# A change to a kernel

A Trainium2 kernel in raw Bass. Each change is traced through the code before it is run; then its result is given, and at the end why.

## The kernel

This version passes the check below. Parts that the changes do not touch are left out, as marked.

~~~python
from contextlib import ExitStack
import numpy as np
import concourse.bass as bass
from concourse import mybir
F32 = mybir.dt.float32
F32R = mybir.dt.float32r
BF16 = mybir.dt.bfloat16
ALU = mybir.AluOpType
ACT = mybir.ActivationFunctionType
AX = mybir.AxisListType
P = 128
NF4 = np.array([-1.0, -0.6961928009986877, -0.5250730514526367, -0.39491748809814453,
# ... lines 13 to 16 left out
BOUNDS = (NF4[:-1] + NF4[1:]) * np.float32(0.5)
LEVELS = len(BOUNDS)
QBLOCK = 64
EPS = 1e-5
TINY = 1.2e-38
STEEP = float(2.0 ** 64)
# ... lines 23 to 25 left out
def layer_kernel(nc, x, wq, bq, wk, bk, wv, bv, w1, w2, w3, out):
    B, S, E = x.shape
    T = B * S
    KC = E // P
    H, D = 32, 16
    HID = w1.shape[0]
    NJ = -(-HID // P)
    HLAST = HID - (NJ - 1) * P
    Q4 = 4
    BK, TB = 512, 256
    NBK, NHB = T // BK, T // TB
    TI, GI = TB // Q4, 16
    NG = TI // GI
    GG = NHB * NG
    DV = D + 1
    MV = Q4 * DV
# ... lines 42 to 44 left out
    TS = TB + 16
    GROUPS = [range(0, 4), range(4, 8), range(8, NJ)]
    NJG = 4
    STEPS = [(g, b, j) for g in range(len(GROUPS)) for b in range(NBK) for j in GROUPS[g]]
    NS = len(STEPS)
    BLOCK_OF = [g * NBK + b for g, b, _ in STEPS]
    LAST_STEP = [max(s for s in range(NS) if BLOCK_OF[s] == n) for n in range(3 * NBK)]
    FIRST_STEP = [min(s for s in range(NS) if BLOCK_OF[s] == n) for n in range(3 * NBK)]
    def rows_of(j):
        return HLAST if j == NJ - 1 else P
    UNITS = []
    for g, js in enumerate(GROUPS):
        UNITS += [("w", g, j) for j in js] + [("t", g, t) for t in range(2)]
    NU = len(UNITS)
    NU0 = len(GROUPS[0]) + 2
    def valid(g):
        return min(HID, P * (GROUPS[g][-1] + 1)) - P * GROUPS[g][0]
    def even_width(g):
        return -(-valid(g) // QBLOCK) * QBLOCK
    def odd_width(g):
        return -(-(valid(g) + QBLOCK // 2) // QBLOCK) * QBLOCK
    def width(u):
        kind, g, _ = UNITS[u]
        return 2 * E if kind == "w" else even_width(g) + odd_width(g)
    def parts_of(u):
        kind, _, j = UNITS[u]
        return rows_of(j) if kind == "w" else P
# ... lines 72 to 90 stand in the diff
            TURNS += [("w", 1, c) for c in range(KC)] + [("w", 2, c) for c in range(KC)]
# ... lines 92 to 125 stand in the diff
    HIGH = {key: n for n, key in enumerate(k for k in TURNS if k[0] != "ct")}
    with ExitStack() as both, ExitStack() as proj, ExitStack() as att:
        def sb(name, shape, dt, stack=both):
            return stack.enter_context(nc.sbuf_tensor(name, shape, dt))
        def sem(name):
            return both.enter_context(nc.semaphore(name))
        def bank(name, n):
            return both.enter_context(nc.psum_tensor(name, [P, n, 512], F32))
        ident = sb("ident", [P, P], F32)
        bias = sb("bias", [P, 3, KC], F32)
# ... lines 136 to 142 left out
        crec = sb("crec", [P, 2, 7 * Q4], F32)
        smax = sb("smax", [P, 2, GI], F32)
        nf_max = sb("nf_max", [P, 2, NBMAX], F32)
        nf_den = sb("nf_den", [P, NBMAX], F32)
# ... lines 147 to 163 stand in the diff
        stacks = (st_0, st_1)
        ctx = sb("ctx", [MV, H, P], F32, att)
        prob = sb("prob", [P, 2, GI, H], F32, att)
# ... lines 167 to 181 stand in the diff
        ps_p = bank("ps_p", 4)
        s_ident = sem("s_ident")
        s_const = sem("s_const")
        s_vzero = sem("s_vzero")
        s_pad = sem("s_pad")
        s_x = [sem(f"s_xin{b}") for b in range(NBK)]
        s_w = [sem(f"s_win{i}") for i in range(3)]
        s_bias = sem("s_bias")
        s_tr = sem("s_tr")
        s_th = sem("s_th")
        s_tl = sem("s_tl")
        s_proj = sem("s_proj")
        s_qh = sem("s_qh")
        s_qr = sem("s_qr")
# ... lines 196 to 206 stand in the diff
        s_exp = sem("s_exp")
        s_probT = sem("s_probT")
        s_pv = sem("s_pv")
        s_ctx = sem("s_ctx")
        s_crec = sem("s_crec")
        s_y = sem("s_y")
# ... lines 213 to 222 left out
        s_nrec = sem("s_nrec")
        s_nnorm = sem("s_nnorm")
# ... lines 225 to 230 stand in the diff
        s_silu = sem("s_silu")
        s_hid = sem("s_hid")
# ... lines 233 to 235 left out
        s_sum = sem("s_sum")
# ... lines 237 to 244 left out
        def wait(eng, s, value):
            if value > 0:
                eng.wait_ge(s, value)
# ... lines 248 to 258 stand in the diff
        def slot_of(i, part):
            return part if i == 0 else 2 - part
        def psum_free(eng, tau):
            b, k = divmod(tau, 3 * KC)
            if k < 2 * KC:
                eng.wait_ge(s_qr, 2 * KC * b + k + 1)
            else:
                eng.wait_ge(s_vev, KC * b + k - 2 * KC + 1)
        def down_over(eng, step):
            n = BLOCK_OF[step]
            if step == LAST_STEP[n]:
                eng.wait_ge(s_sum, Q4 * (n + 1))
            else:
# ... lines 272 to 283 stand in the diff
            kind, u, s = key
            kind, g, k = UNITS[u]
            src = turn_bank(("f", u, s))
            if kind == "w":
                jj, rows = k - GROUPS[g][0], rows_of(k)
                src = src.rearrange("p (c h) -> p c h", c=KC)[:, :, 0:rows]
                return src, [t[:, s, :, jj * P:jj * P + rows] for t in f1[g % 2]]
            js = GROUPS[g][2 * s:2 * s + 2]
            rows, n = rows_of(js[-1]), len(js)
            src = src.rearrange("h (j r p) -> h j r p", j=2, r=2)[0:rows, 0:n]
            dst = [t[0:rows, 2 * s:2 * s + n, TB * k:TB * k + TB].rearrange("h j (p r) -> h j r p", r=2)
                   for t in f3[g % 2]]
            if n == 1:
                src, dst = src[:, 0], [d[:, 0] for d in dst]
            return src, dst
        def cols(b, e=None):
            return slice(Q4 * b, Q4 * b + Q4)
        block = both.enter_context(nc.Block())
        @block.sync
        def _(sp):
            loaded = [0]
            def load_x(b):
                for e in range(2):
# ... lines 307 to 318 stand in the diff
                    return
                loaded[0] += 1
                kind, g, k = UNITS[u]
                wait(sp, s_ny, LEVELS * (u - 1))
                if kind == "w":
                    for w in range(2):
                        sp.dma_start(nf_w[0:parts_of(u), u % 2, E * w:E * w + E],
                                     (w1, w2)[w][P * k:P * k + parts_of(u), :]).then_inc(s_nld[u % 2], 16)
                else:
                    rows = w3_pairs[P * k:P * k + P]
                    first, n, odd = P * GROUPS[g][0], even_width(g), odd_width(g)
                    sp.dma_start(nf_w[:, u % 2, 0:n], rows[:, first:first + n]).then_inc(s_nld[u % 2], 16)
                    first += HID - QBLOCK // 2
                    sp.dma_start(nf_w[:, u % 2, n:n + odd], rows[:, first:first + odd]).then_inc(s_nld[u % 2], 16)
            def levels(n, state=[0]):
# ... lines 334 to 339 stand in the diff
                for first, n in runs:
                    sp.dma_start(stack[row:row + D * n].rearrange("r h t -> r (h t)"),
                                 qk_d[i, hb, first * E:(first + n) * E].rearrange("(r h) t -> r (h t)", h=H)
                                 ).then_inc(s_ld, 16)
# ... lines 344 to 362 stand in the diff
            for tau in range(3 * KC * NBK + 1):
                b, k = divmod(tau - 1, 3 * KC)
                if tau and k < 2 * KC:
                    i, m = divmod(k, KC)
                    n = 2 * KC * b + k
# ... lines 368 to 386 stand in the diff
            sp.wait_ge(s_vzero, 1 + Q4)
            load_v(0)
            load_stack(0, 1)
# ... lines 390 to 405 stand in the diff
                    sp.dma_start(x1_d[b, :, :, c], x1_st[:, c % 2].bitcast(F32)).then_inc(s_stx[c % 2], 16)
            def load_x1(n):
                if n == 0:
                    sp.wait_ge(s_score, GG)
                elif n == 1:
                    sp.wait_ge(s_tr, TURN[("ct", NBK - 1, len(HEADS) - 1)] + 1)
                else:
                    sp.wait_ge(s_up, LAST_STEP[n - 2] + 1)
                x1_stored(sp, n % NBK)
                sp.dma_start(x1_hl[n % 2][:].bitcast(F32), x1_d[n % NBK]).then_inc(s_ldx[n % 2], 16)
            def store_out(b, q):
                sp.wait_ge(s_o, Q4 * b + q + 1)
                for e in range(2):
                    t0 = BK * b + TB * e + TI * q
                    sp.dma_start(of[t0:t0 + TI, :], part[TI * e:TI * e + TI, Q4 * b + q]).then_inc(s_out, 16)
            load_x1(0)
# ... lines 422 to 428 stand in the diff
                        sp.wait_ge(s_tl, TURN[key] + 1)
                        sp.dma_start(x1_d[bb, :, :, c], x1_st[:, c % 2].bitcast(F32)).then_inc(s_stx[c % 2], 16)
# ... lines 431 to 438 left out
            sp.wait_ge(s_out, 16 * 2 * Q4 * NBK)
        @block.gpsimd
        def _(pool):
            pool.memset(qk_p[:, :, :, BK:], 0.0).then_inc(s_pad, 1)
            pool.memset(ident[:], 0.0).then_inc(s_ident, 1)
            pool.wait_ge(s_ident, 1)
            pool.affine_select(out=ident[:], in_=ident[:], compare_op=ALU.not_equal, fill=1.0, base=0,
                               pattern=[[-1, P]], channel_multiplier=1).then_inc(s_ident, 1)
            for i in range(LEVELS):
# ... lines 448 to 457 stand in the diff
                pool.tensor_tensor(rstd[:], ve[:], half_neg[:], ALU.pow).then_inc(s_rstd, 1)
            for n in range(Q4 * NBK):
                q = n % Q4
                pool.wait_ge(s_ve2, n + 1)
                wait(pool, s_o, n - Q4 + 1)
                pool.tensor_tensor(rstd[:, q:q + 1], ve[:, q:q + 1], half_neg[:, 0:1], ALU.pow).then_inc(s_rstd2, 1)
        @block.scalar
        def _(act):
            level = [0]
            def steep(n):
                for at in range(level[0], min(level[0] + n, LEVELS * NU)):
# ... lines 469 to 473 left out
                    act.activation(nf_y[0:p, at % NY, 0:w], nf_w[0:p, u % 2, 0:w], ACT.Identity,
                                   bias=bound_b[0:p, i:i + 1], scale=STEEP).then_inc(s_ny, 1)
                level[0] = min(level[0] + n, LEVELS * NU)
            def high(key):
                act.wait_ge(s_tr, TURN[key] + 1)
                kind, k, c = key
                if kind == "w":
                    dst, src = w_hl[k][:, 0, c], turn_bank(key)
                elif kind == "x":
                    if k >= 2:
                        act.wait_ge(s_proj, 3 * KC * (k - 1))
                    dst, src = x_hl[k % 2][:, 0, c], turn_bank(key)
                elif kind == "xt":
                    wait(act, s_stx[c % 2], 16 * (2 * k + c // 2))
                    dst, src = x1_st[:, c % 2, 0], turn_bank(key)
                else:
                    src, dst = turn_shape(key)
                    dst = dst[0]
                    g = UNITS[k][1]
                    if g == 0:
                        act.wait_ge(s_score, GG)
                    elif g == 1:
                        x1_stored(act, NBK - 1)
                    else:
                        down_over(act, NBK * NJG - 1)
                act.activation(dst, src, ACT.Copy).then_inc(s_th, 1)
            def part_high(n):
                b, k = divmod(n, 2 * KC)
# ... lines 502 to 520 stand in the diff
                act.activation(prob[:, G % 2], prob[:, G % 2], ACT.Exp, scale=1.0 / float(np.sqrt(np.float32(D)))
                               ).then_inc(s_exp, 1)
            def context(G):
                hb, g = divmod(G, NG)
                b, e = divmod(hb, 2)
                act.wait_ge(s_pv, G + 1)
                if e == 0 and g == 0 and b:
# ... lines 528 to 534 stand in the diff
                for q in range(Q4):
                    t = part[:, Q4 * b + q]
                    act.activation(t, t, ACT.Identity, bias=nmr[:, q:q + 1], scale=rstd[:, q:q + 1]
                                   ).then_inc(s_x1, 1)
            def norm_2(b, q):
# ... lines 540 to 550 stand in the diff
                i, m = divmod(k, KC)
                if b == 0 and i < 2:
                    high(("w", i + 1, m))
# ... lines 554 to 560 left out
                else:
                    if m == 0:
                        part_middle(2 * KC * b + 2 * KC - 1)
# ... lines 564 to 584 stand in the diff
                g, b, j = STEPS[s]
                rows = rows_of(j)
                act.wait_ge(s_gate, s + 1)
                if s == 0:
                    act.wait_ge(s_y, len(HEADS) * NBK)
                wait(act, s_hl, s - 1)
                act.activation(silu[0:rows, s % 2], ps_s[0:rows, 0], ACT.Silu).then_inc(s_silu, 1)
# ... lines 592 to 605 left out
        def _(pe):
# ... lines 607 to 610 left out
            def turn(key):
                n = TURN[key]
                wait(pe, s_tl, n - 1)
                kind, k, c = key
                dst = turn_bank(key)
                if kind == "w":
                    pe.wait_ge(s_w[k], 16 * Q4)
                    for m in range(KC):
                        t = pe.transpose(dst[:, m * P:(m + 1) * P], wst[:, k % 2, m, c * P:(c + 1) * P], ident[:])
                elif kind == "x":
                    pe.wait_ge(s_x[k], 32)
                    for q in range(Q4):
                        t = pe.transpose(dst.rearrange("p (e q i) -> p e q i", e=2, q=Q4)[:, :, q],
                                         part[:, Q4 * k + q, c * P:(c + 1) * P], ident[:])
                elif kind == "ct":
                    pe.wait_ge(s_ctx, 2 * NG * (k + 1))
                    for a, h in enumerate(HEADS[c]):
                        t = pe.transpose(dst[:, a * MV:(a + 1) * MV], ctx[:, h], ident[0:MV, 0:MV])
                elif kind == "xt":
                    pe.wait_ge(s_x1, Q4 * (k + 1))
                    for q in range(Q4):
# ... lines 632 to 651 stand in the diff
                i, m = divmod(k, KC)
                if tau >= 3:
                    psum_free(pe, tau - 3)
                if k == 0:
                    pe.wait_ge(s_th, HIGH[("x", b, KC - 1)] + 1)
                    pe.wait_ge(s_tl, TURN[("x", b, KC - 1)] + 1)
                if b == 0 and m == 0:
                    pe.wait_ge(s_th, HIGH[("w", i, KC - 1)] + 1)
                    pe.wait_ge(s_tl, TURN[("w", i, KC - 1)] + 1)
# ... lines 661 to 665 left out
            def scores(G):
                hb, g = divmod(G, NG)
                if g == 0:
                    pe.wait_ge(s_ldq[hb % 2], 16 * 3 * (hb // 2 + 1))
                    pe.wait_ge(s_ldk[hb % 2], 16 * 3 * (hb // 2 + 1))
                wait(pe, s_ssub, G - 1)
                q_st, k_st = stacks[hb % 2]
                for i in range(GI):
                    for q in range(Q4):
                        s = q * TI + g * GI + i
                        t = pe.matmul(ps_s[32 * q:32 * q + 32, G % 2, i * H:(i + 1) * H],
                                      q_st[:, :, s], k_st[:, :, s], start=True, stop=True)
# ... lines 678 to 691 stand in the diff
                g, b, j = STEPS[s]
                n, jj, rows = BLOCK_OF[s], j - GROUPS[g][0], rows_of(j)
                if s == FIRST_STEP[n]:
                    pe.wait_ge(s_ldx[n % 2], 16 * (n // 2 + 1))
                if b == 0:
                    last = ("f", UNITS.index(("w", g, j)), 1)
                    pe.wait_ge(s_th, HIGH[last] + 1)
                    pe.wait_ge(s_tl, TURN[last] + 1)
# ... lines 700 to 709 left out
            def down(s):
                g, b, j = STEPS[s]
                n, jj, rows = BLOCK_OF[s], j - GROUPS[g][0], rows_of(j)
# ... lines 713 to 735 left out
            for tau in range(3 * KC * NBK):
                b, k = divmod(tau, 3 * KC)
                i, m = divmod(k, KC)
                if b == 0 and i < 2:
                    turn(("w", i + 1, m))
                elif b + 1 < NBK and i == 2:
                    turn(("x", b + 1, m))
# ... lines 743 to 751 stand in the diff
                    turn(key)
            values(GG - 2)
            for key in TAIL_1:
# ... lines 755 to 770 left out
        def _(dve):
# ... lines 772 to 782 left out
            def reciprocal(u):
                p, nb = parts_of(u), width(u) // QBLOCK
                dve.wait_ge(s_nden, u + 1)
                dve.reciprocal(nf_rec[0:p, 0:nb], nf_den[0:p, 0:nb]).then_inc(s_nrec, 1)
            def normalise(u):
                p, w = parts_of(u), width(u)
                dve.wait_ge(s_nrec, u + 1)
                v = blocks(nf_w[0:p, u % 2, 0:w])
                dve.tensor_tensor(v, v, nf_rec[0:p, 0:w // QBLOCK].unsqueeze(2).to_broadcast(
                    [p, w // QBLOCK, QBLOCK]), ALU.mult).then_inc(s_nnorm, 1)
# ... lines 793 to 799 stand in the diff
            def lift(n):
# ... lines 801 to 811 stand in the diff
                        dve.wait_ge(s_nacc, at)
                        dve.scalar_tensor_tensor(out=acc, in0=y, scalar=float(NF4[i + 1]), in1=acc,
# ... lines 814 to 819 left out
            def low(key):
                dve.wait_ge(s_th, HIGH[key] + 1)
                kind, k, c = key
                src = turn_bank(key)
# ... lines 824 to 831 left out
                dve.tensor_tensor(lo, src, hi.bitcast(F32), ALU.subtract).then_inc(s_tl, 1)
            def part_rest(n):
                b, k = divmod(n, 2 * KC)
# ... lines 835 to 846 stand in the diff
            def highest(G):
                dve.wait_ge(s_score, G + 1)
# ... lines 849 to 853 left out
            def swap(G):
                dve.wait_ge(s_exp, G + 1)
# ... lines 856 to 876 stand in the diff
                    dve.bn_stats(st6[:, q], part[:, Q4 * b + q]).then_inc(s_bn, 1)
                for q in range(Q4):
                    dve.wait_ge(s_bn, Q4 * b + q + 1)
                    dve.bn_aggr(mv[:, q], st6[:, q]).then_inc(s_mv, 1)
                dve.wait_ge(s_mv, Q4 * (b + 1))
                dve.tensor_scalar(ve[:], mv[:, :, 1], EPS, None, ALU.add).then_inc(s_ve, 1)
            def mean_shift(b):
                dve.wait_ge(s_rstd, b + 1)
                dve.scalar_tensor_tensor(out=nmr[:], in0=mv[:, :, 0], scalar=-1.0, in1=rstd[:],
                                         op0=ALU.mult, op1=ALU.mult).then_inc(s_nmr, 1)
# ... lines 887 to 908 left out
            for G in range(GG):
                highest(G)
                if G:
                    swap(G - 1)
                else:
# ... lines 914 to 932 stand in the diff
            mean_shift(NBK - 1)
            for key in TAIL_3[2:]:
                low(key)
            def drain(n):
                b = n % NBK
                for q in range(Q4):
                    dve.wait_ge(s_sum, Q4 * n + q + 1)
                    t = part[:, Q4 * b + q]
                    dve.tensor_tensor(t, ps_p[:, q], t, ALU.add).then_inc(s_drain, 1)
# ... lines 942 to 956 left out
            for s in range(NS):
                g, b, j = STEPS[s]
                n, rows = BLOCK_OF[s], rows_of(j)
# ... lines 960 to 975 left out
def kernel(**inputs):
# ... lines 977 to 980 left out
    for name in _INS:
        a = np.ascontiguousarray(inputs[name])
        arrays[f"in_{name}"] = a
        args.append(nc.dram_tensor(f"in_{name}", a.shape, mybir.dt.from_np(a.dtype), kind="ExternalInput").ap())
    shape = inputs["L0_attn_hidden_states"].shape
    args.append(nc.dram_tensor("out_0", shape, F32, kind="ExternalOutput").ap())
# ... lines 987 to 989 left out
~~~

## The check

Each version is built for the chip and then run in the instruction-level simulator with its race detector on. The run must end, and the outputs must be finite and agree with the reference within bounds. A version can fail by a data race, a semaphore race, a deadlock, NaN or inf, wrong values, a read of memory that it has not written, or a refusal by the build. The simulator fills memory that was never written with NaN and refuses most reads of bytes that still belong to an earlier tile. The race detector takes semaphore waits and drains, with what follows from them, as order. Queue order serves between TensorE's matmuls and transposes, except in the row-tile case below; on another engine it does not order a compute instruction's write after an earlier compute instruction's read, whatever the distance. It also counts as data races, when nothing orders them, two engines on one PSUM bank and 32-partition quadrant, reads included; two matmuls from different row tiles of one tiling mode into one bank and quadrant; and two Pool instructions in which different Q7 cores both read or both write the same 16 partitions, the cores being counted from each operand's start partition. A wait on an engine's compute instruction covers its earlier compute instructions. Most reads of SBUF or PSUM bytes last written under another tensor's name are refused, padding included.

## Change 1, to the kernel above

~~~diff
--- before.py
+++ after.py
@@ -72,19 +72,21 @@
     WMAX = max(width(u) for u in range(NU))
     NBMAX = WMAX // QBLOCK
     NY = 3
+    NQK, NV, NPV = 6, 4, 4
+    TV = TI + 8
     xf = x.rearrange("b s e -> (b s) e")
     of = out.rearrange("b s e -> (b s) e")
     w3_pairs = w3.rearrange("(r two) h -> r (two h)", two=2)
     qk_d = nc.dram_tensor("qk_parts", [2, NHB, 3 * E, TS], BF16, kind="Internal").ap()
     v_d = nc.dram_tensor("v_blocks", [NHB, E, TB], F32, kind="Internal").ap()
+    dq_d = nc.dram_tensor("dequantised", [NU, P, WMAX], F32, kind="Internal").ap()
     x1_d = nc.dram_tensor("x1_parts", [NBK, P, 2, KC, BK], F32, kind="Internal").ap()
-    LV_P = [1, 1, 1, 1, 1, 1, 1, 1, 1, 2, 1, 2] * NBK
-    LV_P[:4] = [0] * 4
+    LV_P = [1, 1, 1, 1, 1, 1, 1, 1, 1, 2, 2, 2] * NBK
+    LV_P[:4] = [0, 1, 1, 1]
     LV_A = [2] * GG
-    LV_F = [(2, 2)] * (8 * NJG) + [(0, 0)] * (NS - 8 * NJG)
-    LV_F[:2] = [(0, 2)] * 2
-    LV_F[2] = (0, 4)
-    LV_F[4:20] = [(2, 3)] * 16
+    for b in range(NBK - 1):
+        LV_A[8 * b + 10:8 * b + 13] = [1, 1, 1]
+    LV_F = [(2, 3)] * (8 * NJG) + [(0, 0)] * (NS - 8 * NJG)
     TURNS = [("w", 0, c) for c in range(KC)] + [("x", 0, c) for c in range(KC)]
     for b in range(NBK):
         if b == 0:
@@ -92,34 +94,43 @@
         if b + 1 < NBK:
             TURNS += [("x", b + 1, c) for c in range(KC)]
     HEADS = [range(0, 7), range(7, 14), range(14, 21), range(21, 28), range(28, 32)]
-    CT_AT = {8 * b + 10: b for b in range(NBK - 1)}
-    XT_AT = {8 * b + 13 + k: [("xt", b, 2 * k), ("xt", b, 2 * k + 1)] for b in range(NBK - 1) for k in range(2)}
+    CT_AT, XT_AT, MOMENTS_AT, NORM_AT, F_AT = {}, {}, {}, {}, {}
+    for b in range(NBK - 1):
+        for k in range(len(HEADS)):
+            CT_AT.setdefault(8 * b + 10 + k // 2, []).append(("ct", b, k))
+        MOMENTS_AT[8 * b + 12] = b
+        NORM_AT[8 * b + 13] = b
+        for c in range(KC):
+            XT_AT.setdefault(8 * b + 14 + c // 2, []).append(("xt", b, c))
+    LATE = {8 * b + 8 + k: 8 * b + 13 for b in range(NBK - 1) for k in range(2)}
+    CONTEXT_AT = {}
     for G in range(GG):
-        if G in CT_AT:
-            TURNS += [("ct", CT_AT[G], k) for k in range(len(HEADS))]
-        TURNS += XT_AT.get(G, [])
-    TAIL_1 = [("f", 0, s) for s in range(2)]
-    TAIL_2 = [("f", u, s) for u in range(1, 3) for s in range(2)]
-    TAIL_3 = [("f", u, s) for u in range(3, NU0) for s in range(2)]
+        CONTEXT_AT.setdefault(max(G + 3, LATE.get(G, 0)), []).append(G)
+    for G in range(GG):
+        TURNS += CT_AT.get(G, []) + XT_AT.get(G, [])
+    T_UNITS = [u for u in range(NU0) if UNITS[u][0] == "t"]
+    W_UNITS = [u for u in range(NU0) if UNITS[u][0] == "w"]
+    TAIL_1 = [("f", u, s) for u in T_UNITS for s in range(2)]
+    TAIL_2 = [("f", u, s) for u in W_UNITS[:1] for s in range(2)]
+    TAIL_3 = [("f", u, s) for u in W_UNITS[1:] for s in range(2)]
     TURNS += TAIL_1 + TAIL_2 + [("ct", NBK - 1, k) for k in range(len(HEADS))] + TAIL_3
     F_TURNS = {0: [("xt", NBK - 1, 0), ("xt", NBK - 1, 1)], 1: [("xt", NBK - 1, 2), ("xt", NBK - 1, 3)]}
     done = 0
-    finished = {}
+    finished = []
     for at, n in enumerate(LV_P + LV_A + [sum(p) for p in LV_F]):
         done += n
         while len(finished) < NU and done >= LEVELS * (len(finished) + 1):
-            finished[len(finished)] = at - len(LV_P) - len(LV_A)
-    for u in range(len(finished), NU):
-        finished[u] = 8 * NJG
+            finished.append(at - len(LV_P) - len(LV_A))
+    assert len(finished) == NU and finished[NU0 - 1] < -4
+    RELOAD_AT = {}
     at = 2
     for u in range(NU0, NU):
         g = UNITS[u][1]
-        at = max(at, finished[u] + 1, (g - 2) * NBK * NJG + NBK * NJG + 1 if g == 2 else 0)
-        for s in range(2):
-            if len(F_TURNS.get(at, [])) >= 2:
-                at += 1
-            F_TURNS.setdefault(at, []).append(("f", u, s))
-    assert done >= LEVELS * NU
+        at = max(at, finished[u] + 2, NBK * NJG + 2 if g == 2 else 0)
+        if len(F_TURNS.get(at, [])) >= 2:
+            at += 1
+        F_TURNS[at] = [("f", u, s) for s in range(2)]
+        RELOAD_AT.setdefault(max(finished[u] + 1, 0 if g == 1 else NBK * NJG + 1), []).append(u)
     for s in range(NS):
         TURNS += F_TURNS.get(s, [])
     TURN = {key: n for n, key in enumerate(TURNS)}
@@ -147,17 +158,16 @@
         nf_rec = sb("nf_rec", [P, NBMAX], F32)
         part = sb("part", [P, T // P, E], F32)
         nf_w = sb("nf_w", [P, 2, WMAX], F32)
-        nf_acc = sb("nf_acc", [P, 2, WMAX], F32)
+        nf_acc = sb("nf_acc", [P, WMAX], F32)
+        nf_st = sb("nf_st", [P, WMAX], F32)
         nf_y = sb("nf_y", [P, NY, WMAX], F32)
         w_hl = [sb(f"w_hl{i}", [P, 2, KC, E], F32R, proj) for i in range(3)]
         x_hl = [sb(f"x_hl{i}", [P, 2, KC, BK], F32R, proj) for i in range(2)]
-        qk_p = sb("qk_p", [P, 3, 3, BK + TS - TB], BF16, proj)
+        qk_p = sb("qk_p", [P, NQK, 3, BK + TS - TB], BF16, proj)
         qk_r = sb("qk_r", [P, 3, BK], F32, proj)
-        v_t = sb("v_t", [P, 2, BK], F32, proj)
-        gap = sb("gap", [P, 256], F32, proj)
+        v_t = sb("v_t", [P, NV, BK], F32, proj)
+        room = sb("room", [P, 2200], F32, proj)
         wst = sb("wst", [P, 2, KC, E], F32, proj)
-        gap2 = sb("gap2", [P, 640], F32, proj)
-        dq0 = sb("dq0", [P, 2 * E * len(GROUPS[0]) + 2 * (even_width(0) + odd_width(0))], F32, proj)
         proj.close()
         st_0 = [sb(n, [KS, H, TS], BF16, att) for n in ("q_st0", "k_st0")]
         st_1 = [sb(n, [KS, H, TS], BF16, att) for n in ("q_st1", "k_st1")]
@@ -167,15 +177,22 @@
         probT = sb("probT", [P, 2, GI, H], F32, att)
         y_tmp = sb("y_tmp", [P, 7 * Q4 * D], F32, att)
         x1_st = sb("x1_st", [P, 2, 2, BK], F32R, att)
-        v_bd = sb("v_bd", [P, MV, TI], F32, att)
+        v_bd_1 = sb("v_bd_1", [P, MV, TV], F32, att)
+        v_bd_0 = sb("v_bd_0", [P, MV, TV], F32, att)
+        v_bd = (v_bd_0, v_bd_1)
         att.close()
-        f1_a = [sb(n, [P, 2, KC, NJG * P], F32R) for n in ("f1_ha", "f1_la")]
-        f3_a = [sb(n, [P, NJG, E], F32R) for n in ("f3_ha", "f3_la")]
+        f1_la = sb("f1_la", [P, 2, KC, NJG * P], F32R)
+        f3_la = sb("f3_la", [P, NJG, E], F32R)
+        f3_ha = sb("f3_ha", [P, NJG, E], F32R)
+        f1_ha = sb("f1_ha", [P, 2, KC, NJG * P], F32R)
         x1_hl = [sb(f"x1_hl{i}", [P, 2, KC, BK], F32R) for i in range(2)]
         hid_hl = sb("hid_hl", [P, 2, 2, BK], F32R)
         silu = sb("silu", [P, 2, BK], F32)
-        f1_b = [sb(n, [P, 2, KC, NJG * P], F32R) for n in ("f1_hb", "f1_lb")]
-        f3_b = [sb(n, [P, NJG, E], F32R) for n in ("f3_hb", "f3_lb")]
+        f1_hb = sb("f1_hb", [P, 2, KC, NJG * P], F32R)
+        f1_lb = sb("f1_lb", [P, 2, KC, NJG * P], F32R)
+        f3_lb = sb("f3_lb", [P, NJG, E], F32R)
+        f3_hb = sb("f3_hb", [P, NJG, E], F32R)
+        f1_a, f3_a, f1_b, f3_b = (f1_ha, f1_la), (f3_ha, f3_la), (f1_hb, f1_lb), (f3_hb, f3_lb)
         f1, f3 = (f1_a, f1_b), (f3_a, f3_b)
         ps_t = bank("ps_t", 2)
         ps_s = bank("ps_s", 2)
@@ -196,11 +213,11 @@
         s_qm = sem("s_qm")
         s_ql = sem("s_ql")
         s_vev = sem("s_vev")
-        s_stq = [sem(f"s_stq{i}") for i in range(3)]
-        s_stv = [sem(f"s_stv{i}") for i in range(2)]
+        s_stq = [sem(f"s_stq{i}") for i in range(NQK)]
+        s_stv = [sem(f"s_stv{i}") for i in range(NV)]
         s_ldq = [sem(f"s_ldq{i}") for i in range(2)]
         s_ldk = [sem(f"s_ldk{i}") for i in range(2)]
-        s_ldv = sem("s_ldv")
+        s_ldv = [sem(f"s_ldv{i}") for i in range(2)]
         s_score = sem("s_score")
         s_smax = sem("s_smax")
         s_ssub = sem("s_ssub")
@@ -225,6 +242,8 @@
         s_ny = sem("s_ny")
         s_nacc = sem("s_nacc")
         s_dq = sem("s_dq")
+        s_dst = sem("s_dst")
+        s_rld = [sem(f"s_rld{u}") for u in range(NU)]
         s_ldx = [sem(f"s_ldx{i}") for i in range(2)]
         s_gate = sem("s_gate")
         s_up = sem("s_up")
@@ -248,11 +267,11 @@
         def of_slot(n, slot, slots):
             return (n - slot + slots - 1) // slots
         def parts_stored(eng, tiles):
-            for r in range(3):
-                wait(eng, s_stq[r], 32 * of_slot(tiles, r, 3))
+            for r in range(NQK):
+                wait(eng, s_stq[r], 32 * of_slot(tiles, r, NQK))
         def values_stored(eng, tiles):
-            for r in range(2):
-                wait(eng, s_stv[r], 16 * of_slot(tiles, r, 2))
+            for r in range(NV):
+                wait(eng, s_stv[r], 16 * of_slot(tiles, r, NV))
         def x1_stored(eng, b):
             for r in range(2):
                 eng.wait_ge(s_stx[r], 16 * 2 * (b + 1))
@@ -272,12 +291,6 @@
                 eng.wait_ge(s_down, step + 1 - n)
         def blocks(t):
             return t.rearrange("p (b k) -> p b k", k=QBLOCK)
-        def dequantised(u):
-            kind, g, k = UNITS[u]
-            if u >= NU0:
-                return nf_acc[0:parts_of(u), u % 2, 0:width(u)]
-            at = 2 * E * k if kind == "w" else 2 * E * len(GROUPS[0]) + width(u) * k
-            return dq0[:, at:at + width(u)]
         def turn_bank(key):
             return ps_t[:, TURN[key] % 2]
         def turn_shape(key):
@@ -307,12 +320,6 @@
                     sp.dma_start(part[TI * e:TI * e + TI, cols(b)],
                                  xf[BK * b + TB * e:BK * b + TB * e + TB, :].rearrange("(q i) f -> i q f", q=Q4)
                                  ).then_inc(s_x[b], 16)
-            def load_w(i):
-                if i == 2:
-                    sp.wait_ge(s_tr, TURN[("w", 0, KC - 1)] + 1)
-                w = (wq, wk, wv)[i].rearrange("(h m q) e -> q h m e", m=KC, q=Q4)
-                for q in range(Q4):
-                    sp.dma_start(wst[32 * q:32 * q + 32, i % 2], w[q]).then_inc(s_w[i], 16)
             def load_unit():
                 u = loaded[0]
                 if u == NU:
@@ -334,6 +341,32 @@
                 state[0] += n
                 while loaded[0] < NU and state[0] >= LEVELS * (loaded[0] - 1):
                     load_unit()
+            def store_unit(u):
+                sp.wait_ge(s_dq, u + 1)
+                sp.dma_start(dq_d[u, 0:parts_of(u), 0:width(u)], nf_st[0:parts_of(u), 0:width(u)]).then_inc(s_dst, 16)
+            stored = [0]
+            def store_units(slot):
+                while stored[0] < NU and finished[stored[0]] < slot:
+                    store_unit(stored[0])
+                    stored[0] += 1
+            def reload(u):
+                kind, g, k = UNITS[u]
+                sp.wait_ge(s_dst, 16 * (u + 1))
+                if kind == "w":
+                    at = P * (k - GROUPS[g][0])
+                    for w in range(2):
+                        sp.dma_start(f1[g % 2][1][0:parts_of(u), w, :, at:at + P].bitcast(F32),
+                                     dq_d[u, 0:parts_of(u), E * w:E * w + E].rearrange("p (c k) -> p c k", c=KC)
+                                     ).then_inc(s_rld[u], 16)
+                else:
+                    for r, first in enumerate((0, even_width(g) + QBLOCK // 2)):
+                        home = f3[g % 2][1][:, :, TB * k + P * r:TB * k + P * r + P].bitcast(F32)
+                        whole = valid(g) // P
+                        sp.dma_start(home[:, 0:whole], dq_d[u, :, first:first + P * whole].rearrange(
+                            "p (j h) -> p j h", h=P)).then_inc(s_rld[u], 16)
+                        if valid(g) % P:
+                            sp.dma_start(home[:, whole, 0:valid(g) % P],
+                                         dq_d[u, :, first + P * whole:first + valid(g)]).then_inc(s_rld[u], 16)
             def load_stack(i, hb):
                 stack, runs, s_ld = stacks[hb % 2][i], (Q_RUNS, K_RUNS)[i], (s_ldq, s_ldk)[i][hb % 2]
                 row = 0
@@ -344,19 +377,16 @@
                     row += D * n
             def load_v(hb):
                 for q in range(Q4):
-                    sp.dma_start(v_bd[32 * q:32 * q + 32, DV * q:DV * q + D],
+                    sp.dma_start(v_bd[hb % 2][32 * q:32 * q + 32, DV * q:DV * q + D, 0:TI],
                                  v_d[hb].rearrange("(d t) s -> t d s", d=D)[:, :, TI * q:TI * q + TI]
-                                 ).then_inc(s_ldv, 16)
+                                 ).then_inc(s_ldv[hb % 2], 16)
             load_x(0)
-            load_w(0)
             load_unit()
-            load_w(1)
             for i, v in enumerate((bq, bk, bv)):
                 for q in range(Q4):
                     sp.dma_start(bias[32 * q:32 * q + 32, i, :], v.rearrange("(h m q) -> q h m", m=KC, q=Q4)[q],
                                  allow_slow_non_contiguous=True).then_inc(s_bias, 16)
             load_unit()
-            load_w(2)
             for b in range(1, NBK):
                 load_x(b)
             sp.wait_ge(s_pad, 1)
@@ -368,19 +398,19 @@
                     sp.wait_ge(s_ql, n + 1)
                     for e in range(2):
                         sp.dma_start(qk_d[i, 2 * b + e].rearrange("(a f) t -> f a t", a=3)[P * m:P * m + P],
-                                     qk_p[:, n % 3, :, TB * e:TB * e + TS]).then_inc(s_stq[n % 3], 16)
+                                     qk_p[:, n % NQK, :, TB * e:TB * e + TS]).then_inc(s_stq[n % NQK], 16)
                 elif tau:
                     m = k - 2 * KC
                     n = KC * b + m
                     sp.wait_ge(s_vev, n + 1)
                     sp.dma_start(v_d[2 * b:2 * b + 2, P * m:P * m + P].rearrange("e f t -> f e t"),
-                                 v_t[:, n % 2].rearrange("p (e t) -> p e t", e=2)).then_inc(s_stv[n % 2], 16)
+                                 v_t[:, n % NV].rearrange("p (e t) -> p e t", e=2)).then_inc(s_stv[n % NV], 16)
+                store_units(tau - len(LV_P) - len(LV_A))
                 if tau < len(LV_P):
                     levels(LV_P[tau])
-                if tau == 3 * KC * NBK - 4:
-                    sp.wait_ge(s_proj, tau)
-                    parts_stored(sp, 2 * KC)
-                    load_stack(0, 0)
+            sp.wait_ge(s_proj, 3 * KC * NBK - KC)
+            parts_stored(sp, 2 * KC)
+            load_stack(0, 0)
             sp.wait_ge(s_proj, 3 * KC * NBK)
             load_stack(1, 0)
             values_stored(sp, KC)
@@ -390,16 +420,24 @@
             load_stack(1, 1)
             for G in range(GG):
                 hb, g = divmod(G, NG)
+                store_units(G - len(LV_A))
                 levels(LV_A[G])
-                if g == 1 and hb:
-                    sp.wait_ge(s_pv, NG * hb)
-                    values_stored(sp, KC * (hb // 2 + 1))
-                    load_v(hb)
+                if g == 1 and hb + 1 < NHB:
+                    if hb:
+                        sp.wait_ge(s_pv, NG * hb)
+                    else:
+                        sp.wait_ge(s_vzero, 2 + 2 * Q4)
+                    values_stored(sp, KC * ((hb + 1) // 2 + 1))
+                    load_v(hb + 1)
                 if g == 3 and hb + 2 < NHB:
                     sp.wait_ge(s_score, NG * hb + NG)
                     parts_stored(sp, 2 * KC * ((hb + 2) // 2 + 1))
                     load_stack(0, hb + 2)
                     load_stack(1, hb + 2)
+                if G == GG - NG:
+                    sp.wait_ge(s_score, GG - NG)
+                    for u in T_UNITS + W_UNITS:
+                        reload(u)
                 for key in XT_AT.get(G, []):
                     _, b, c = key
                     sp.wait_ge(s_tl, TURN[key] + 1)
@@ -422,7 +460,14 @@
             load_x1(1)
             for s in range(NS):
                 g, b, j = STEPS[s]
+                store_units(s)
                 levels(sum(LV_F[s]))
+                if s == 0:
+                    sp.wait_ge(s_pv, GG)
+                if s == NBK * NJG + 1:
+                    sp.wait_ge(s_sum, Q4 * NBK)
+                for u in RELOAD_AT.get(s, []):
+                    reload(u)
                 for key in F_TURNS.get(s, []):
                     if key[0] == "xt":
                         _, bb, c = key
@@ -448,10 +493,15 @@
                 pool.memset(bound_b[:, i:i + 1], -level_bound(i) * STEEP).then_inc(s_const, 1)
             pool.memset(half_neg[:], -0.5).then_inc(s_const, 1)
             pool.wait_ge(s_tr, TURN[("w", 2, KC - 1)] + 1)
-            pool.memset(v_bd[:], 0.0).then_inc(s_vzero, 1)
-            pool.wait_ge(s_vzero, 1)
-            for q in range(Q4):
-                pool.memset(v_bd[32 * q:32 * q + 32, DV * q + D], 1.0).then_inc(s_vzero, 1)
+            for slot in range(2):
+                if slot:
+                    pool.wait_ge(s_ql, 2 * KC * NBK)
+                    parts_stored(pool, 2 * KC * NBK)
+                    values_stored(pool, KC * NBK)
+                pool.memset(v_bd[slot][:], 0.0).then_inc(s_vzero, 1)
+                pool.wait_ge(s_vzero, (1 + Q4) * slot + 1)
+                for q in range(Q4):
+                    pool.memset(v_bd[slot][32 * q:32 * q + 32, DV * q + D], 1.0).then_inc(s_vzero, 1)
             for b in range(NBK):
                 pool.wait_ge(s_ve, b + 1)
                 pool.wait_ge(s_const, LEVELS + 1)
@@ -502,19 +552,19 @@
                 i, m = divmod(k, KC)
                 tau = 3 * KC * b + k
                 act.wait_ge(s_proj, tau + 1)
-                wait(act, s_stq[n % 3], 32 * (n // 3))
-                act.activation(qk_p[:, n % 3, slot_of(i, 0), 0:BK], ps_p[:, tau % 3], ACT.Identity,
+                wait(act, s_stq[n % NQK], 32 * (n // NQK))
+                act.activation(qk_p[:, n % NQK, slot_of(i, 0), 0:BK], ps_p[:, tau % 3], ACT.Identity,
                                bias=bias[:, i, m:m + 1]).then_inc(s_qh, 1)
             def part_middle(n):
                 i = n % (2 * KC) // KC
                 act.wait_ge(s_qr, n + 1)
-                act.activation(qk_p[:, n % 3, slot_of(i, 1), 0:BK], qk_r[:, n % 3], ACT.Copy).then_inc(s_qm, 1)
+                act.activation(qk_p[:, n % NQK, slot_of(i, 1), 0:BK], qk_r[:, n % 3], ACT.Copy).then_inc(s_qm, 1)
             def value(n):
                 b, m = divmod(n, KC)
                 tau = 3 * KC * b + 2 * KC + m
                 act.wait_ge(s_proj, tau + 1)
-                wait(act, s_stv[n % 2], 16 * (n // 2))
-                act.activation(v_t[:, n % 2], ps_p[:, tau % 3], ACT.Identity, bias=bias[:, 2, m:m + 1]
+                wait(act, s_stv[n % NV], 16 * (n // NV))
+                act.activation(v_t[:, n % NV], ps_p[:, tau % 3], ACT.Identity, bias=bias[:, 2, m:m + 1]
                                ).then_inc(s_vev, 1)
             def exp(G):
                 act.wait_ge(s_ssub, G + 1)
@@ -528,7 +578,7 @@
                     act.wait_ge(s_tr, TURN[("ct", b - 1, len(HEADS) - 1)] + 1)
                 at = TI * e + GI * g
                 act.activation(ctx[:, :, at:at + GI],
-                               ps_p[0:MV, (3, 0)[G % 2]].rearrange("p (i h) -> p h i", h=H), ACT.Copy
+                               ps_p[0:MV, (G + 3) % NPV].rearrange("p (i h) -> p h i", h=H), ACT.Copy
                                ).then_inc(s_ctx, 1)
             def norm_1(b):
                 act.wait_ge(s_nmr, b + 1)
@@ -540,11 +590,18 @@
                 act.wait_ge(s_nmr2, Q4 * b + q + 1)
                 t = part[:, Q4 * b + q]
                 act.activation(t, t, ACT.Identity, bias=nmr[:, q:q + 1], scale=rstd[:, q:q + 1]).then_inc(s_o, 1)
-            act.wait_ge(s_const, LEVELS + 1)
+            def load_w(i):
+                w = (wq, wk, wv)[i].rearrange("(h m q) e -> q h m e", m=KC, q=Q4)
+                for q in range(Q4):
+                    act.dma_start(wst[32 * q:32 * q + 32, i % 2], w[q]).then_inc(s_w[i], 16)
+            load_w(0)
+            load_w(1)
             for c in range(KC):
                 high(("w", 0, c))
+            load_w(2)
             for c in range(KC):
                 high(("x", 0, c))
+            act.wait_ge(s_const, LEVELS + 1)
             act.wait_ge(s_bias, 16 * 3 * Q4)
             for tau in range(3 * KC * NBK):
                 b, k = divmod(tau, 3 * KC)
@@ -564,21 +621,23 @@
                     value(KC * b + m)
                 steep(LV_P[tau])
             for G in range(GG):
-                if G >= 3:
-                    context(G - 3)
+                for at in CONTEXT_AT.get(G, []):
+                    context(at)
                 steep(LV_A[G] // 2)
                 exp(G)
                 for key in XT_AT.get(G, []):
                     high(key)
-                if G - 1 in CT_AT:
-                    norm_1(CT_AT[G - 1])
+                if G in NORM_AT:
+                    norm_1(NORM_AT[G])
                 steep(LV_A[G] - LV_A[G] // 2)
             context(GG - 3)
-            high(TAIL_1[0])
+            for key in TAIL_1:
+                high(key)
             context(GG - 2)
-            high(TAIL_1[1])
+            for key in TAIL_2:
+                high(key)
             context(GG - 1)
-            for key in TAIL_2 + TAIL_3:
+            for key in TAIL_3:
                 high(key)
             norm_1(NBK - 1)
             for s in range(NS):
@@ -632,20 +691,19 @@
                         t = pe.transpose(dst[:, q * P:(q + 1) * P], part[:, Q4 * k + q, c * P:(c + 1) * P], ident[:])
                 else:
                     u, s = k, c
-                    pe.wait_ge(s_dq, u + 1)
-                    src = dequantised(u)
                     kind, g, k = UNITS[u]
+                    pe.wait_ge(s_rld[u], 64 if kind == "t" and valid(g) % P else 32)
                     if kind == "w":
-                        rows = rows_of(k)
+                        rows, jj = rows_of(k), k - GROUPS[g][0]
+                        src = f1[g % 2][1][0:rows, s, :, jj * P:jj * P + P].bitcast(F32)
                         for c in range(KC):
-                            t = pe.transpose(dst[:, c * P:c * P + rows],
-                                             src[:, E * s + P * c:E * s + P * c + P], ident[0:rows, 0:rows])
+                            t = pe.transpose(dst[:, c * P:c * P + rows], src[:, c], ident[0:rows, 0:rows])
                     else:
                         for a, j in enumerate(GROUPS[g][2 * s:2 * s + 2]):
-                            for r, first in enumerate((0, even_width(g) + QBLOCK // 2)):
-                                first += P * (2 * s + a)
+                            src = f3[g % 2][1][:, 2 * s + a, TB * k:TB * k + TB].bitcast(F32)
+                            for r in range(2):
                                 t = pe.transpose(dst[0:rows_of(j), TB * a + P * r:TB * a + P * r + P],
-                                                 src[:, first:first + rows_of(j)], ident[:])
+                                                 src[:, P * r:P * r + rows_of(j)], ident[:])
                 t.then_inc(s_tr, 1)
             def project(tau):
                 b, k = divmod(tau, 3 * KC)
@@ -678,14 +736,14 @@
                 t.then_inc(s_score, 1)
             def values(G):
                 hb, g = divmod(G, NG)
-                if G == 1:
+                if G == 0:
                     pe.wait_ge(s_vev, KC * NBK)
                 if g == 0:
-                    pe.wait_ge(s_ldv, 16 * Q4 * (hb + 1))
+                    pe.wait_ge(s_ldv[hb % 2], 16 * Q4 * (hb // 2 + 1))
                 pe.wait_ge(s_probT, G + 1)
-                wait(pe, s_ctx, G - 1)
+                wait(pe, s_ctx, G - NPV + 1)
                 for i in range(GI):
-                    t = pe.matmul(ps_p[0:MV, (3, 0)[G % 2], i * H:(i + 1) * H], v_bd[:, :, g * GI + i],
+                    t = pe.matmul(ps_p[0:MV, (G + 3) % NPV, i * H:(i + 1) * H], v_bd[hb % 2][:, :, g * GI + i],
                                   probT[:, G % 2, i], start=True, stop=True)
                 t.then_inc(s_pv, 1)
             def gate_up(s):
@@ -743,9 +801,8 @@
                 project(tau)
             for G in range(GG):
                 scores(G)
-                if G in CT_AT:
-                    for k in range(len(HEADS)):
-                        turn(("ct", CT_AT[G], k))
+                for key in CT_AT.get(G, []):
+                    turn(key)
                 if G >= 2:
                     values(G - 2)
                 for key in XT_AT.get(G, []):
@@ -793,7 +850,8 @@
             def scale(u):
                 p, w = parts_of(u), width(u)
                 dve.wait_ge(s_nacc, LEVELS * (u + 1))
-                dve.tensor_tensor(blocks(dequantised(u)), blocks(nf_acc[0:p, u % 2, 0:w]),
+                wait(dve, s_dst, 16 * u)
+                dve.tensor_tensor(blocks(nf_st[0:p, 0:w]), blocks(nf_acc[0:p, 0:w]),
                                   nf_max[0:p, u % 2, 0:w // QBLOCK].unsqueeze(2).to_broadcast(
                                       [p, w // QBLOCK, QBLOCK]), ALU.mult).then_inc(s_dq, 1)
             BEFORE = {9: biggest, 10: denominator, 11: reciprocal, 12: normalise}
@@ -801,11 +859,10 @@
                 for at in range(level[0], min(level[0] + n, LEVELS * NU)):
                     u, i = divmod(at, LEVELS)
                     p, w = parts_of(u), width(u)
-                    acc, y = nf_acc[0:p, u % 2, 0:w], nf_y[0:p, at % NY, 0:w]
+                    acc, y = nf_acc[0:p, 0:w], nf_y[0:p, at % NY, 0:w]
                     dve.wait_ge(s_ny, at + 1)
                     if i == 0:
-                        if u - 2 >= NU0:
-                            dve.wait_ge(s_tr, TURN[("f", u - 2, 1)] + 1)
+                        wait(dve, s_dq, u)
                         dve.tensor_scalar(acc, y, float(NF4[1]), float(NF4[0]), ALU.min, ALU.max
                                           ).then_inc(s_nacc, 1)
                     else:
@@ -835,12 +892,12 @@
                 i, m = divmod(k, KC)
                 dve.wait_ge(s_qh, n + 1)
                 dve.scalar_tensor_tensor(out=qk_r[:, n % 3], in0=ps_p[:, (3 * KC * b + k) % 3],
-                                         scalar=bias[:, i, m:m + 1], in1=qk_p[:, n % 3, slot_of(i, 0), 0:BK],
+                                         scalar=bias[:, i, m:m + 1], in1=qk_p[:, n % NQK, slot_of(i, 0), 0:BK],
                                          op0=ALU.add, op1=ALU.subtract).then_inc(s_qr, 1)
             def part_low(n):
                 i = n % (2 * KC) // KC
                 dve.wait_ge(s_qm, n + 1)
-                dve.tensor_tensor(qk_p[:, n % 3, slot_of(i, 2), 0:BK], qk_r[:, n % 3], qk_p[:, n % 3, slot_of(i, 1), 0:BK],
+                dve.tensor_tensor(qk_p[:, n % NQK, slot_of(i, 2), 0:BK], qk_r[:, n % 3], qk_p[:, n % NQK, slot_of(i, 1), 0:BK],
                                   ALU.subtract).then_inc(s_ql, 1)
             def scores_of(G):
                 return ps_s[:, G % 2].rearrange("p (i t) -> p i t", t=H)
@@ -856,21 +913,21 @@
                 wait(dve, s_pv, G - 1)
                 dve.transpose(probT[:, G % 2].rearrange("p i h -> p (i h)"),
                               prob[:, G % 2].rearrange("p i h -> p (i h)")).then_inc(s_probT, 1)
-            def add_context(b):
-                for k, hs in enumerate(HEADS):
-                    key = ("ct", b, k)
-                    n, h = len(HEADS) * b + k, len(hs)
-                    dve.wait_ge(s_tr, TURN[key] + 1)
-                    src = turn_bank(key)[:, 0:h * MV].rearrange("p (h q d) -> p h q d", q=Q4, d=DV)
-                    rec = crec[:, k % 2, 0:h * Q4].rearrange("p (h q) -> p h q", q=Q4)
-                    dve.reciprocal(rec, src[:, :, :, D]).then_inc(s_crec, 1)
-                    dve.wait_ge(s_crec, n + 1)
-                    tmp = y_tmp[:, 0:h * Q4 * D].rearrange("p (h q d) -> p h q d", q=Q4, d=D)
-                    dve.tensor_tensor(tmp, src[:, :, :, 0:D], rec.unsqueeze(3).to_broadcast([P, h, Q4, D]), ALU.mult
-                                      ).then_inc(s_tl, 1)
-                    dve.wait_ge(s_tl, TURN[key] + 1)
-                    y = part[:, cols(b), D * hs[0]:D * (hs[-1] + 1)].rearrange("p q (h d) -> p h q d", d=D)
-                    dve.tensor_tensor(y, y, tmp, ALU.add).then_inc(s_y, 1)
+            def add_context(key):
+                _, b, k = key
+                hs = HEADS[k]
+                n, h = len(HEADS) * b + k, len(hs)
+                dve.wait_ge(s_tr, TURN[key] + 1)
+                src = turn_bank(key)[:, 0:h * MV].rearrange("p (h q d) -> p h q d", q=Q4, d=DV)
+                rec = crec[:, k % 2, 0:h * Q4].rearrange("p (h q) -> p h q", q=Q4)
+                dve.reciprocal(rec, src[:, :, :, D]).then_inc(s_crec, 1)
+                dve.wait_ge(s_crec, n + 1)
+                tmp = y_tmp[:, 0:h * Q4 * D].rearrange("p (h q d) -> p h q d", q=Q4, d=D)
+                dve.tensor_tensor(tmp, src[:, :, :, 0:D], rec.unsqueeze(3).to_broadcast([P, h, Q4, D]), ALU.mult
+                                  ).then_inc(s_tl, 1)
+                dve.wait_ge(s_tl, TURN[key] + 1)
+                y = part[:, cols(b), D * hs[0]:D * (hs[-1] + 1)].rearrange("p q (h d) -> p h q d", d=D)
+                dve.tensor_tensor(y, y, tmp, ALU.add).then_inc(s_y, 1)
             def moments(b):
                 dve.wait_ge(s_y, len(HEADS) * (b + 1))
                 for q in range(Q4):
@@ -914,19 +971,21 @@
                     parts_stored(dve, 2 * KC * NBK)
                     values_stored(dve, KC * NBK)
                 shift(G)
-                if G - 1 in CT_AT:
-                    mean_shift(CT_AT[G - 1])
+                if G in NORM_AT:
+                    mean_shift(NORM_AT[G])
                 lift(LV_A[G] // 2)
-                if G in CT_AT:
-                    add_context(CT_AT[G])
-                    moments(CT_AT[G])
+                for key in CT_AT.get(G, []):
+                    add_context(key)
+                if G in MOMENTS_AT:
+                    moments(MOMENTS_AT[G])
                 for key in XT_AT.get(G, []):
                     low(key)
                 lift(LV_A[G] - LV_A[G] // 2)
             swap(GG - 1)
             for key in TAIL_1 + TAIL_2:
                 low(key)
-            add_context(NBK - 1)
+            for k in range(len(HEADS)):
+                add_context(("ct", NBK - 1, k))
             moments(NBK - 1)
             for key in TAIL_3[:2]:
                 low(key)
~~~

### Trace

1. The hunks, in order.
- Constants: `NQK, NV, NPV = 6, 4, 4`, `TV = 72`, DRAM `dq_d`, new `LV_P`, `LV_A`, `LV_F`.
- Tables: `ct` turns at G = 8b+10..12, moments 8b+12, norm 8b+13, `xt` 8b+14..15; `CONTEXT_AT`, `RELOAD_AT`, tails reordered.
- SBUF: one `nf_acc`, new `nf_st`, larger `qk_p` and `v_t`, `room`, no `dq0`; two `v_bd`; `f1`/`f3` reordered.
- Semaphores: `s_stq`×6, `s_stv`×4, `s_ldv`×2, `s_dst`, `s_rld`×NU; helpers follow.
- SP: `load_w` removed; `store_unit`, `reload` added; `load_v` by slot; `load_stack(0, 0)` moved.
- Pool: memsets of `v_bd` looped over two slots.
- ACT: new slot moduli, context bank `(G + 3) % NPV`, `load_w`.
- PE: `f` turns read the low halves of `f1`/`f3`; `values` uses four banks.
- DVE: `scale` writes `nf_st`; `add_context` per key.

2. Shapes. E = 512, KC = 4, TI = 64, NG = 4. The shapes of x and w1 are not printed; the constants fit NBK = 4, GG = 32, NJ = 11, HID = 1376, NU = 17, LEVELS = 15. Level sums: 59 + 55 + 160 = 274 ≥ 255. Unit 5 needs 90 levels, reached at G = 16, so `finished[5]` = -16 < -4. The assert holds.

3. Overlays, byte offsets from the shared base, alignment padding ignored.
- proj: `w_hl` 0–49152, `x_hl` –81920, `qk_p` –100928, `qk_r` –107072, `v_t` –115264, `room` –124064, `wst` –140448.
- att: `st_0` 0–34816, `st_1` –69632, `ctx` –86016, `x1_st` 96000–104192, `v_bd_1` –123776, `v_bd_0` –143360.
- FFN: `f1_la` 0–16384, `f3_la` –24576, `f3_ha` –32768, `f1_ha` –49152, `f1_hb` 94208–110592, `f1_lb` –126976, `f3_lb` –135168, `f3_hb` –143360.
The peak is 143360, the size of the FFN set before the change; `nf_acc` plus `nf_st` equals the old `nf_acc`. No growth.

4. Does each overlay write wait for the last user? `v_bd_0` covers `wst` and unused `room`: `pool.wait_ge(s_tr, TURN[("w", 2, KC - 1)] + 1)`. `v_bd_1` covers `qk_r` and `v_t`: waits on `s_ql` 32 and `values_stored`. Group 0 reloads land below 24576, inside `st_0`, last read at G = 27: `sp.wait_ge(s_score, 28)`. Group 1 reloads land on both `v_bd`: `sp.wait_ge(s_pv, GG)` at s = 0. Group 2 reloads follow `s_sum` 16. `q_st0` (0–17408) covers `w_hl0` and the head of `w_hl1`; `s_proj` 44 covers every q and k projection. All closed.

5. Dequantisation chain. `scale(u)` waits `s_dst` 16u; `store_unit(u)` waits `s_dq` u+1. One store is in flight at a time, so `s_dst` values are unambiguous. The first level of unit u overwrites `nf_acc` after `wait(dve, s_dq, u)`. `reload` posts 32 for a `w` unit, 32 for `t` in groups 0 and 1, and 64 in group 2 (352 = 2·128 + 96, four DMAs); PE waits for the same totals. The bitcast keeps both DMA sides F32. The turn reads only reloaded columns (`rows_of(j)` = 96 for j = 10), and `low` overwrites them after `s_th`, which follows `s_tr`. Sound.

6. `load_w` on ACT. The removed wait on `s_tr` for i = 2 is replaced by `high(("w", 0, 3))`, whose `act.wait_ge(s_tr, ...)` has the same value and precedes `load_w(2)` in the ACT stream.

7. Context banks. G = 0, 1, 2, 3 use banks 3, 0, 1, 2; `values(G)` waits `s_ctx` G-3, so context(G-4) has left the bank. `values(0)` waits `s_vev` 16; DVE's last projection read (tau 43) was awaited by `psum_free` at tau 46. A cycle from the late contexts? Contexts 8, 9, 10 run at ACT slot 13 and need the last `ct` turn and `values(10)`, both at PE slot 12. `values(11)` needs context 7 (slot 10); `values(12)` at PE slot 14 needs context 8. G = 29, 30, 31 fall to the tail. No cycle.

8. `load_v(hb + 1)` writes the slot last read by hb-1, after `s_pv` 4·hb; for hb = 0 after `s_vzero` 10. `s_ldv[hb % 2]` reads 64 at hb = 0, 1 and 256 at hb = 6, 7, as PE expects. `TV` padding is zeroed by the full memset and `values` indexes columns below 64.

9. FFN turns. Levels done after step s: 114 + 5(s+1). Unit 11 finishes at s = 13 and turns at 15, before group 1 starts at 16. Unit 16 finishes at 28 and turns at 30, before 32. In time. `LV_P[1]` = 1 needs `normalise(0)` early; the DVE prologue is left out.

10. Pool neighbours. The stream is: zero `v_bd[0]` (`s_vzero` 1), wait 1, four memsets `v_bd[0][32 * q:32 * q + 32, ...]` (2..5), then waits on `s_ql`, `s_stq`, `s_stv`, then `pool.memset(v_bd[1][:], 0.0)`. Counted from the start partition, the q = 1 memset has cores 0 and 1 writing partitions 32–63; the full memset has cores 2 and 3 writing them. q = 2 and 3 differ likewise. The Trainium skill, GPSIMD Engine Reference, states that consecutive Pool instructions are no barrier between Q7 cores. The check counts different cores both writing the same 16 partitions as a race.

11. Is that pair ordered? Pool does not wait for `s_vzero` 5 before the second zeroing; its next wait (6) comes after it. Through another engine? The only printed wait for 5 is `sp.wait_ge(s_vzero, 1 + Q4)`, which stands after every `s_stq` and `s_stv` store has been issued, so those increments carry no knowledge of the four memsets. `s_ql` comes from DVE, fed by ACT and PE projections, none of which waits on `s_vzero` in the printed lines. Before the change the next Pool instruction waited on `s_ve`, which follows `load_v(0)` and hence `s_vzero` 5. After slot 1, `s_ve` follows `values` on `load_v(1)` and `s_vzero` 10, so only the middle pair is open.

12. Weighing. Overlays, counts and banks close. The slot 0 quadrant memsets and the slot 1 full memset are unordered on every schedule, at the end of the projection phase, before attention begins. The doubt is whether the detector applies the core rule to different tensors; as worded it goes by partitions, not bytes. The unseen DVE prologue ranks below, as a mere possibility of a hang. The forecast is a data race on Pool.

Verdict before the run: it fails with a data race (chance of passing: 27 in 100).

### Result

The version failed with a data race.

~~~text
RaceCondition: Serialization hazard (Pool instruction with Q7 core 0 writing SBUF partitions 32-47 then Pool instruction with Q7 core 2 writing SBUF partitions 32-47): the earlier instruction is Pool instruction #27 and engine Pool is only synchronized with Pool instructions through #25 when the current instruction issues; two Q7 cores both reading, or both writing, the same 16 SBUF partitions at the same time can corrupt data and hang the Pool engine (seen on trn2 hardware). Make the Pool engine wait for the earlier instruction's completion before it issues the current one.
Earlier instruction:
I-669 :  PL Memset out=[dt.float32@v_bd_0_set+159048:[[4896, 32], [1, 72]]] mode=Const constant=1065353216  update:S[s_vzero]++1
Current instruction:
I-683 :  PL Memset wait:S[s_stv3]>=64 out=[dt.float32@v_bd_1_set:[[4896, 128], [1, 4896]]] mode=Const constant=0  update:S[s_vzero]++1
~~~

## Trying a fix

Steps 10 and 11 found this fault: Pool instruction #27 is the q = 1 memset of `v_bd_0`, core 0 on partitions 32-47; the `v_bd_1` memset has core 2 there, with Pool synchronized only through #25. A wait for `s_vzero` 5 must precede it.

~~~diff
--- before.py
+++ after.py
@@ -496,4 +496,5 @@
             for slot in range(2):
                 if slot:
+                    pool.wait_ge(s_vzero, 1 + Q4)
                     pool.wait_ge(s_ql, 2 * KC * NBK)
                     parts_stored(pool, 2 * KC * NBK)
~~~

The wait counts the first full memset and all four quadrant memsets, so the second zeroing follows them on every core. All five increments come from earlier Pool instructions, so no cycle arises. The remaining risk is a fault that this early stop hid, in the reloads, the late contexts or the unseen DVE prologue; the printed overlays and counts make that less likely. Chance of passing: 80 in 100.

The patched version passed the check.

The run confirms that the wait for `s_vzero` 5 removes the reported pair and that no hidden fault stops the check; the patched version was not run on a chip. The patch cures the fault: both slots are still filled in the same order, and the added wait is only for Pool's own five memsets. No part of the change is given up, and the printed Pool code shows no other such seam.

## Why change 1 failed

The deciding rule comes from the check and the message: different Q7 cores, counted from each operand's start partition, may not both read or both write the same 16 partitions unless a wait that covers the earlier instruction, or an explicit drain, stands between them, even on different tensors; here both write. Before the change, the next Pool instruction waited on `s_ve`, which follows `load_v(0)` and so the fifth `s_vzero` increment. The message says that such a pair can corrupt data and hang the Pool engine on trn2.

The trace in hindsight. Steps 10 and 11 decided it, and both hold. Step 2 rested on inferred shapes. The message's row of 4896 = 68·72 matches `v_bd`, whose shape comes from printed constants, and its `s_stv3` wait of 64 fits only KC·NBK from 16 to 19, hence NBK = 4 with KC = 4; the inferred HID stays unconfirmed. Step 9 left the DVE prologue unseen. The result settles step 12's doubt: the core rule applies across different tensors. The patched version passes with the same prologue, overlays and counts, so the possible hang does not occur in the simulator.

To carry over. When a change places a Pool instruction after another whose operand starts at a different partition and overlaps its partition range, so that different cores both read or both write the same 16 partitions, check that Pool waits for the earlier one's completion, directly or through another engine, or that an explicit drain of Pool stands between them, even where the tensors differ. Looping an init sequence over slots can create such a pair at the seam between trips.
